# A change to a kernel

A Trainium2 kernel in Tile for eight cores. Each change is traced through the code before it is run; then its result is given, and at the end why.

## The inputs

From the reference program:

~~~python
kernel_name = 'mk_vit_tower_d1_tok_img4096_r4_a9e5e8'
~~~

The reference program's inputs, by name, type and shape, before any split over the cores:

~~~text
x: bfloat16 [32, 64, 64, 2]
L0_tok_A_abslog: bfloat16 [64, 64]
L0_tok_A_phase: bfloat16 [64, 64]
L0_attn_Wq: bfloat16 [1024, 4096]
L0_attn_Wk: bfloat16 [1024, 1024]
L0_attn_Wv: bfloat16 [1024, 1024]
L0_attn_Wo: bfloat16 [4096, 1024]
L0_ffn_gate_w: bfloat16 [8, 1024]
L0_ffn_base_w: bfloat16 [1024, 1024]
L0_ffn_base_b: bfloat16 [1024]
L0_ffn_lora_A: bfloat16 [8, 16, 1024]
L0_ffn_lora_B: bfloat16 [8, 1024, 16]
~~~

## The kernel

This version passes the check below.

~~~python
import math
import ml_dtypes
import numpy as np
from concourse import mybir
from concourse.kernels.custom_comms.mesh import tile_mesh_alltoall_device
from concourse.kernels.custom_comms.operand import get_peer_info
from concourse.libnrt import PhysicalAddress, logical_to_physical_core_id
BF = mybir.dt.bfloat16
F32 = mybir.dt.float32
ALU = mybir.AluOpType
ACT = mybir.ActivationFunctionType
AX = mybir.AxisListType
GROUP = [list(range(8))]
CORES = ("core_a", "core_b", "hbm")
TWO_PI = 2.0 * math.pi
ROUND = 1.5 * 2.0**23
GCLAMP = 80.0
def input_shard_spec():
    return {
        "x": (None, CORES, None, None),
        "L0_tok_A_abslog": (CORES, None),
        "L0_tok_A_phase": (CORES, None),
    }
def _tables():
    p = np.arange(128)
    t = p % 64
    c = {}
    c["ident"] = np.eye(128)
    same = (p[:, None] // 64) == (p[None, :] // 64)
    tri = (t[:, None] <= t[None, :]).astype(np.float64) - (t[:, None] <= 31)
    c["tri"] = np.where(same, tri, 0.0)
    half = np.arange(64)
    inv = 1.0 / 10000.0 ** (2.0 * half / 128)
    fr = t[:, None] * inv[None, :]
    cos, sin = np.cos(fr), np.sin(fr)
    c["cosk"] = np.concatenate([cos, cos], 1)
    c["sink"] = np.concatenate([-sin, sin], 1)
    s = 1.0 / math.sqrt(128.0)
    c["cosq"] = c["cosk"] * s
    c["sinq"] = c["sink"] * s
    col = np.arange(64)
    valid = col[None, :] <= t[:, None]
    c["madd"] = np.tile(np.where(valid, 0.0, -1e30), (1, 4))
    c["m01"] = np.where(valid, 1.0, 0.0)
    c["ones"] = np.full((128, 128), 1.0 / 1024)
    names = ["ident", "tri", "cosk", "sink", "cosq", "sinq", "madd", "m01", "ones"]
    pos, at = {}, 0
    for n in names:
        pos[n] = (at, at + c[n].shape[1])
        at += c[n].shape[1]
    bf = np.concatenate([c[n] for n in names], 1).astype(ml_dtypes.bfloat16)
    main, fine = np.arange(128.0), 128.0 * np.arange(8)
    bm = np.zeros((8, 1152))
    for h in range(8):
        bm[h, 128 * h : 128 * h + 128] = main
        bm[h, 1024 + 16 * h : 1040 + 16 * h] = np.concatenate([fine, fine])
    bp = np.zeros((26, 1152))
    left = bm / TWO_PI
    for k in range(3):
        bp[8 * k : 8 * k + 8] = left.astype(ml_dtypes.bfloat16).astype(np.float64)
        left = left - bp[8 * k : 8 * k + 8]
    quarter = np.tile(np.repeat([0.25, 0.5], 8), 8)
    bp[24] = np.concatenate([np.full(1024, 0.25), quarter])
    bp[25] = np.concatenate([np.zeros(1024), quarter + 0.25])
    half = np.zeros((2, 128))
    half[0, 0:64] = half[1, 64:128] = 1.0
    return bf, pos, *(a.astype(ml_dtypes.bfloat16) for a in (half, bm, bp))
def kernel(tc, ins, outs):
    nc = tc.nc
    out = outs[0]
    bf_np, pos, half_np, bm_np, bp_np = _tables()
    cb_d = nc.inline_tensor(bf_np, name="cb_table")
    bm_d = nc.inline_tensor(bm_np, name="bm_table")
    bp_d = nc.inline_tensor(bp_np, name="bp_table")
    half_d = nc.inline_tensor(half_np, name="half_table")
    x_d, al_d, ph_d = ins["x"], ins["L0_tok_A_abslog"], ins["L0_tok_A_phase"]
    wq_d, wk_d, wv_d, wo_d = (ins["L0_attn_W" + n] for n in "qkvo")
    gw_d, bw_d, bb_d = ins["L0_ffn_gate_w"], ins["L0_ffn_base_w"], ins["L0_ffn_base_b"]
    la_d, lb_d = ins["L0_ffn_lora_A"], ins["L0_ffn_lora_B"]
    V, S, G, T = nc.vector, nc.scalar, nc.gpsimd, nc.tensor
    def after(inst, *earlier):
        for e in earlier:
            tc.add_manual_dep(
                inst.ins,
                e.ins.name,
                mybir.DependencyInfo(mybir.DependencyClass.NoSync, mybir.DependencyReason.DATA),
                reason="engine order",
            )
        return inst
    with tc.sbuf_pool(name="main", bufs=1) as mp, tc.psum_pool(name="ps", bufs=1) as pp:
        def bank(tag, bufs=1, dt=F32):
            return pp.tile([128, 512 if dt == F32 else 1024], dt, tag=tag, bufs=bufs, name=tag)
        mm_ps = lambda name="mm": bank("mm", 2)
        tr_ps = lambda name="tr": bank("tr", 1, BF)
        sa_ps = lambda name="sa": bank("sa")
        pt_ps = lambda name="pt": bank("pt")
        ot_ps = lambda name="ot": bank("ot")
        ac_ps = lambda name="ac": bank("ac", 2)
        NLE = "natural_log_exp_and_others"
        ring = tc.sbuf_pool(name="ring", bufs=5)
        wp = ring.__enter__()
        tokp = tc.sbuf_pool(name="tokp", bufs=1)
        kp = tokp.__enter__()
        NID = 128
        cb = mp.tile([128, bf_np.shape[1]], BF, name="cb")
        alm = kp.tile([8, 2, 64], BF, name="alm")
        alp = kp.tile([26, 2, 64], BF, name="alp")
        bm = kp.tile([8, 1152], BF, name="bm")
        bp = kp.tile([26, 1152], BF, name="bp")
        xs = kp.tile([128, 2, 128], BF, name="xs")
        for k in range(3):
            nc.sync.dma_start(out=alp[8 * k : 8 * k + 8], in_=ph_d[:, :].unsqueeze(1).broadcast_to([8, 2, 64]))
        nc.scalar.dma_start(out=bp[:], in_=bp_d[:, :])
        nc.scalar.dma_start(out=alp[24:26].rearrange("h d n -> h (d n)"), in_=half_d[:, :])
        nc.sync.dma_start(out=alm[:], in_=al_d[:, :].unsqueeze(1).broadcast_to([8, 2, 64]))
        nc.scalar.dma_start(out=bm[:], in_=bm_d[:, :])
        idt = mp.tile([128, 128], BF, name="idt")
        nc.scalar.dma_start(out=idt[:], in_=cb_d[:, 0:NID])
        S.preload_act_table_set(NLE)
        nc.sync.dma_start(
            out=xs[:], in_=x_d[:, :, :, :].rearrange("(a c) h n r -> (c h) a (n r)", a=2)
        )
        cst = {n: cb[:, a:b] for n, (a, b) in pos.items()}
        ident = idt[:]
        if True:
            def wchunk(src, gate=None, pool=None, tag="w"):
                w = (pool or wp).tile([128, 4096], BF, tag=tag, name=tag)
                v = w[:].rearrange("p (a n) -> p a n", a=src.shape[1])
                if gate is not None:
                    G.tensor_copy(w[0:1, 0:1], gate)
                nc.sync.dma_start(out=v, in_=src)
                return v
            rows = lambda d, n: d[n * 512 : (n + 1) * 512, :].rearrange("(k p) n -> p k n", p=128)
            cols = lambda d, n: d[:, n * 512 : (n + 1) * 512].rearrange("(k p) n -> p k n", p=128)
            bw = [wchunk(rows(bw_d, n)) for n in range(2)]
            nc.sync.dma_start(out=cb[:], in_=cb_d[:, :])
            la = mp.tile([128, 1024], BF, name="la")
            nc.sync.dma_start(out=la[:], in_=la_d[:, :, :].rearrange("e r d -> (e r) d"))
            gw = mp.tile([8, 1024], BF, name="gw")
            nc.sync.dma_start(out=gw[:], in_=gw_d[:, :])
            lb = kp.tile([128, 8, 8, 16], BF, name="lb")
            nc.sync.dma_start(out=lb[:], in_=lb_d[:, :, :].rearrange("e (p k) r -> p e k r", k=8))
            bias = mp.tile([1, 1024], BF, name="bias")
            nc.sync.dma_start(out=bias[:], in_=bb_d[:].unsqueeze(0))
            wk = [wchunk(cols(wk_d, 0))]
            lbk = mp.tile([128, 8, 8, 16], BF, name="lbk")
            G.tensor_copy(lbk[:].rearrange("p k e r -> p e k r"), lb[:])
            aps = ot_ps("aps")
            def outer(w, c0, c1, ps):
                a, t = ((alm, bm), (alp, bp))[w]
                T.matmul(ps, lhsT=a[:].rearrange("h d n -> h (d n)"), rhs=t[:, c0:c1], start=True, stop=True)
                return ps
            for w, a in enumerate((alm, alp)):
                T.matmul(
                    aps[:, 8 * w : 8 * w + 8],
                    lhsT=a[0:8].rearrange("h d n -> h (d n)"),
                    rhs=ident[0:8, 0:8],
                    start=True,
                    stop=True,
                )
            angj_ps, magj_ps = (outer(w, 1024, 1152, aps[:, 128 + 128 * w : 256 + 128 * w]) for w in (1, 0))
            ang_ps = [outer(1, 512 * i, 512 * i + 512, mm_ps()[:]) for i in range(2)]
            mag_ps = [outer(0, 512 * i, 512 * i + 512, ac_ps()[:]) for i in range(2)]
            ang = kp.tile([128, 2, 512], F32, name="ang")
            mag = kp.tile([128, 2, 512], F32, name="mag")
            tab = kp.tile([128, 8, 128], BF, name="tab")
            fj = kp.tile([128, 3, 128], F32, name="fj")
            tv = tab[:].rearrange("p (i h) k -> p i (h k)", i=2)
            sm = kp.tile([128, 12, 2, 8], F32, name="sm")
            apt = kp.tile([128, 2, 8], F32, name="apt")
            s3 = lambda k: sm[:, k]
            def frac(y, r):
                V.tensor_scalar(r, y, ROUND, ROUND, op0=ALU.add, op1=ALU.subtract)
                return V.tensor_tensor(r, y, r, op=ALU.subtract)
            V.tensor_copy(apt[:], aps[:, 0:16].rearrange("p (w h) -> p w h", w=2))
            eA = kp.tile([128, 8], F32, name="eA")
            exps = [S.activation(fj[:, 2], magj_ps, ACT.Exp), S.activation(eA[:], apt[:, 0], ACT.Exp)]
            for i in range(2):
                exps.append(S.activation(mag[:, i], mag_ps[i], ACT.Exp))
            V.tensor_scalar(s3(1)[:, 0], apt[:, 1], 1.0 / TWO_PI, 0.25, op0=ALU.mult, op1=ALU.add)
            V.tensor_scalar(s3(1)[:, 1], apt[:, 1], 1.0 / TWO_PI, None, op0=ALU.mult)
            frac(s3(1), s3(0))
            frac(angj_ps, fj[:, 1])
            sins = [after(S.activation(fj[:, 1], fj[:, 1], ACT.Sin, scale=TWO_PI), *exps)]
            sins.append(after(S.activation(s3(2), s3(0), ACT.Sin, scale=TWO_PI), *exps))
            for i in range(2):
                frac(ang_ps[i], ang[:, i])
                sins.append(after(S.activation(ang[:, i], ang[:, i], ACT.Sin, scale=TWO_PI), *exps))
                G.tensor_tensor(tv[:, i], mag[:, i], ang[:, i], op=ALU.mult)
            nle = after(S.preload_act_table_set(NLE), *sins)
            V.tensor_scalar(s3(3)[:, 1], s3(0)[:, 1], TWO_PI, None, op0=ALU.mult)
            V.tensor_copy(s3(3)[:, 0], apt[:, 0])
            V.tensor_tensor(s3(4), s3(3), s3(3), op=ALU.mult)
            V.tensor_tensor(s3(5)[:, 0], s3(4)[:, 0], s3(4)[:, 1], op=ALU.add)
            V.reciprocal(s3(5)[:, 1], s3(5)[:, 0])
            V.scalar_tensor_tensor(
                s3(6), s3(3), 2.0, s3(5)[:, 1].unsqueeze(1).broadcast_to([128, 2, 8]), op0=ALU.mult, op1=ALU.mult
            )
            b2 = lambda ap: ap.unsqueeze(1).broadcast_to([128, 2, 8])
            V.tensor_tensor(s3(7), s3(2), b2(eA[:]), op=ALU.mult)
            V.tensor_scalar(s3(7)[:, 0], s3(7)[:, 0], -1.0, None, op0=ALU.add)
            V.tensor_tensor(s3(8), s3(7), b2(s3(6)[:, 0]), op=ALU.mult)
            V.tensor_tensor(s3(9), s3(7), b2(s3(6)[:, 1]), op=ALU.mult)
            V.tensor_tensor(s3(10)[:, 0], s3(8)[:, 0], s3(9)[:, 1], op=ALU.add)
            V.tensor_tensor(s3(10)[:, 1], s3(8)[:, 1], s3(9)[:, 0], op=ALU.subtract)
            xd = kp.tile([128, 2, 2, 2, 64], BF, name="xd")
            for r in range(2):
                src = xs[:].rearrange("p a (n r) -> p a r n", r=2)[:, :, r, :]
                G.tensor_copy(xd[:, r], src.unsqueeze(2).broadcast_to([128, 2, 2, 64]))
            cr = bank("pt")
            for r in range(2):
                for a in range(2):
                    k = (2 * r + a) * 128
                    T.matmul(
                        cr[:, k : k + 128],
                        lhsT=xd[:, r, a].rearrange("p d n -> p (d n)"),
                        rhs=ident,
                        start=True,
                        stop=True,
                    )
            crs = kp.tile([128, 2, 8, 32], BF, name="crs")
            for r in range(2):
                after(S.copy(crs[:, r], cr[:, 256 * r : 256 * r + 256].rearrange("p (c h) -> p h c", h=8)), sins[1])
            pq = kp.tile([128, 3, 8, 2, 8], F32, name="pq")
            pab = kp.tile([128, 2, 8, 8], BF, name="pab")
            w1 = kp.tile([128, 8, 8, 32], BF, name="w1")
            w2 = kp.tile([128, 8, 8, 32], BF, name="w2")
            send = kp.tile([128, 8, 256], BF, name="send")
            sv = send[:].rearrange("p s (h j c) -> p h j s c", h=8, j=8)
            V.tensor_tensor(pq[:, 2].rearrange("p h w j -> p (h w j)"), fj[:, 1], fj[:, 2], op=ALU.mult)
            t2 = pq[:, 2].rearrange("p h w j -> p h (w j)")
            for k in range(2):
                V.tensor_tensor(
                    pq[:, k].rearrange("p h w j -> p h (w j)"),
                    t2,
                    s3(10)[:, k].unsqueeze(2).broadcast_to([128, 8, 16]),
                    op=ALU.mult,
                )
            V.tensor_tensor(pab[:, 0], pq[:, 0, :, 0], pq[:, 1, :, 1], op=ALU.add)
            V.tensor_tensor(pab[:, 1], pq[:, 0, :, 1], pq[:, 1, :, 0], op=ALU.subtract)
            for h0, h1, k, eng in ((0, 4, 0, V), (0, 4, 1, V), (4, 6, 1, G), (4, 6, 0, V), (6, 8, 1, G), (6, 8, 0, V)):
                n = h1 - h0
                eng.tensor_tensor(
                    (w1, w2)[k][:, h0:h1],
                    crs[:, k, h0:h1].unsqueeze(2).broadcast_to([128, n, 8, 32]),
                    pab[:, k, h0:h1].unsqueeze(3).broadcast_to([128, n, 8, 32]),
                    op=ALU.mult,
                )
            for q in range(4):
                hp = (mm_ps, mm_ps, ot_ps, sa_ps)[q]()
                for k in range(2):
                    h = 2 * q + k
                    o = hp[:, 256 * k : 256 * k + 256]
                    for i, w in enumerate((w1, w2)):
                        last = T.matmul(o, lhsT=tab[:, h], rhs=w[:, h].rearrange("p j c -> p (j c)"), start=i == 0, stop=i == 1)
                    i4 = o.rearrange("p (j s c) -> p j s c", j=8, s=8)
                    (S.copy if q < 2 else V.tensor_copy)(sv[:, h], i4)
            rec = mp.tile([128, 8, 256], BF, name="rec")
            def keep_warm(src, n):
                ps = bank("pt")
                for _ in range(n):
                    T.matmul(ps[:, 0:256], lhsT=ident, rhs=src, start=True, stop=True)
            keep_warm(send[:, 0], 8)
            tile_mesh_alltoall_device(tc, rec[:], send[:], replica_groups=GROUP)
            rv = rec[:].rearrange("p r (h j c) -> p (r h) j c", h=8, j=8)
            rj = rec[:].rearrange("p r (h j c) -> p j (r h) c", h=8, j=8)
            stat = sa_ps("stat")
            mu = stat[:, 0:256].rearrange("p (h c) -> p h c", c=4)
            sq = mp.tile([128, 2, 8, 128], BF, name="sq")
            hT = mp.tile([128, 8, 4, 64], BF, name="hT")
            hc = mp.tile([128, 8, 4, 64], BF, name="hc")
            rstd = mp.tile([128, 2], F32, name="rstd")
            epst = mp.tile([128, 1], F32, name="epst")
            V.memset(epst[:], 1e-5)
            for j in range(8):
                mean = T.matmul(mu, lhsT=cst["ones"], rhs=rj[:, j], start=j == 0, stop=j == 7)
            var = ot_ps("var")
            for tt in range(2):
                cs = slice(2 * tt, 2 * tt + 2)
                for j in range(0, 8, 4):
                    V.tensor_tensor(
                        hc[:, j : j + 4, cs, :].rearrange("p j c h -> p j h c"),
                        rj[:, j : j + 4, :, cs],
                        mu[:, :, cs].unsqueeze(1).broadcast_to([128, 4, 64, 2]),
                        op=ALU.subtract,
                    )
                S.square(sq[:, tt], hc[:, :, cs, :].rearrange("p j c h -> p j (c h)"))
            def variance(tt):
                v = var[:, tt : tt + 1]
                for j in range(8):
                    T.matmul(v, lhsT=sq[:, tt, j, :], rhs=cst["ones"][:, 0:1], start=j == 0, stop=j == 7)
                after(S.activation(rstd[:, tt : tt + 1], v, ACT.Ln, bias=epst[:]), nle)
                S.activation(rstd[:, tt : tt + 1], rstd[:, tt : tt + 1], ACT.Exp, scale=-0.5)
            wt_ps = lambda: pp.tile([128, 1024], BF, tag="ac", bufs=2, name="wt")
            baseT = mp.tile([128, 8, 1024], BF, name="baseT")
            for i in range(2):
                for j in range(0, 8, 2):
                    t = wt_ps()
                    for k in range(2):
                        for o in range(4):
                            turn = T.transpose(
                                t[:, (4 * k + o) * 128 : (4 * k + o) * 128 + 128],
                                bw[i][:, o, (j + k) * 128 : (j + k) * 128 + 128],
                                ident,
                            )
                            if 4 * i + j // 2 > 1:
                                after(turn, last if 4 * i + j // 2 < 5 else mean)
                    S.copy(baseT[:, j : j + 2, 512 * i : 512 * i + 512], t[:].rearrange("p (j o) -> p j o", j=2))
            xl = lambda j, tt: hc[:, j, 2 * tt : 2 * tt + 2, :].rearrange("p c h -> p (c h)")
            gate = rec[0:1, 0, 0:1]
            one = mp.tile([1, 128], BF, name="one")
            V.memset(one[:], 1.0)
            wv = [wchunk(cols(wv_d, 0), gate)]
            wqs = [wchunk(cols(wq_d, g), gate) for g in range(2)]
            wk.append(wchunk(cols(wk_d, 1), gate))
            for j in range(8):
                G.tensor_copy(hT[:, j].rearrange("p c h -> p h c"), rj[:, j])
            tokp.__exit__(None, None, None)
            wop = tc.sbuf_pool(name="wop", bufs=1, reuse_waits="tile")
            wo_pool = wop.__enter__()
            workp = tc.sbuf_pool(name="workp", bufs=1, reuse_waits="tile")
            kw = workp.__enter__()
            def proj(ps, w, tt):
                for j in range(8):
                    T.matmul(ps[:], lhsT=xl(j, tt), rhs=w[:, j, :], start=j == 0, stop=j == 7)
            def bc(ap, n):
                return ap.unsqueeze(1).broadcast_to([128, n, 128])
            def rope(dst, src, cos, sin, tmp, eng):
                V.tensor_tensor(dst, src, bc(cos, 4), op=ALU.mult)
                V.tensor_tensor(
                    tmp.rearrange("p h (w d) -> p h w d", w=2),
                    src.rearrange("p h (w d) -> p h w d", w=2)[:, :, ::-1, :],
                    sin.rearrange("p (w d) -> p w d", w=2).unsqueeze(1).broadcast_to([128, 4, 2, 64]),
                    op=ALU.mult,
                )
                eng.tensor_tensor(dst, dst, tmp, op=ALU.add)
            def work(shape, dt, name, bufs=2):
                return kw.tile(shape, dt, tag=name, bufs=bufs, name=name)
            Vn = mp.tile([128, 2, 1024], BF, name="Vn")
            kT = mp.tile([128, 8, 2, 2, 128], BF, name="kT")
            eG = mp.tile([128, 2, 1024], BF, name="eG")
            b4 = lambda ap, n: ap.unsqueeze(2).broadcast_to([128, 4, n])
            def scaled(ps, tt):
                qb = work([128, 4, 128], BF, "qb", 4)
                S.mul(qb[:].rearrange("p h d -> p (h d)"), ps[:], rstd[:, tt : tt + 1])
                return qb
            def feature_softmax(qb):
                nm = work([128, 4], F32, "nm", 4)
                Z = work([128, 4], F32, "Z", 4)
                rZ = work([128, 4], F32, "rZ", 4)
                E = work([128, 4, 128], BF, "E", 3)
                V.tensor_reduce(nm[:], qb[:], axis=AX.X, op=ALU.max, negate=True)
                for h in range(4):
                    S.activation(E[:, h, :], qb[:, h, :], ACT.Exp, bias=nm[:, h : h + 1], accum_out=Z[:, h : h + 1])
                V.reciprocal(rZ[:], Z[:])
                G.tensor_tensor(E[:], E[:], b4(rZ[:], 128), op=ALU.mult)
                return E
            def keys(n, tr):
                kbs = []
                for tt in range(2):
                    ps = mm_ps("kps")
                    proj(ps, wk[n], tt)
                    if n == 0:
                        variance(tt)
                    kbs.append(scaled(ps, tt))
                values(n)
                for tt, kb in enumerate(kbs):
                    E = feature_softmax(kb)
                    kb2 = kb[:].rearrange("p h d -> p (h d)")
                    kf = work([128, 512], F32, "kf", 1)
                    na = work([128, 512], BF, "na", 1)
                    V.scalar_tensor_tensor(na[:], kb2, -1.0, kb2, op0=ALU.mult, op1=ALU.max)
                    S.activation(kf[:], na[:], ACT.Exp, scale=-1.0)
                    S.activation(kf[:], kf[:], ACT.Ln, bias=1.0)
                    gg = work([128, 512], BF, "gg", 1)
                    V.scalar_tensor_tensor(gg[:], kb2, 0.0, kf[:], op0=ALU.min, op1=ALU.subtract)
                    gp = sa_ps("gp")
                    T.matmul(gp[:], lhsT=cst["tri"], rhs=gg[:], start=True, stop=True)
                    gc = work([128, 512], F32, "gc", 1)
                    V.tensor_scalar(gc[:], gp[:], GCLAMP * 16, -GCLAMP * 16, op0=ALU.min, op1=ALU.max)
                    S.activation(eG[:, tt, n * 512 : n * 512 + 512], gc[:], ACT.Exp, scale=1.0 / 16)
                    en = work([128, 4, 128], BF, "en", 1)
                    S.activation(en[:].rearrange("p h d -> p (h d)"), gc[:], ACT.Exp, scale=-1.0 / 16)
                    kt = work([128, 8, 128], BF, "qr", 3)
                    tmp = work([128, 4, 128], BF, "tmp", 2)
                    V.tensor_tensor(kt[:, 4:8, :], E[:], en[:], op=ALU.mult)
                    rope(kt[:, 0:4, :], kb[:], cst["cosk"], cst["sink"], tmp[:], G)
                    t = tr()
                    for h in range(8):
                        T.transpose(t[:, h * 128 : h * 128 + 128], kt[:, h, :], ident)
                    V.tensor_copy(
                        kT[:, 4 * n : 4 * n + 4, :, tt, :],
                        t[:].rearrange("p (w h s) -> p h w s", w=2, h=4),
                    )
            def values(n):
                for tt in range(2):
                    ps = mm_ps("vps")
                    proj(ps, wv[n], tt)
                    if n == 0:
                        V.tensor_scalar(Vn[:, tt, 0:512], ps[:], rstd[:, tt : tt + 1], None, op0=ALU.mult)
                    else:
                        S.mul(Vn[:, tt, 512:1024], ps[:], rstd[:, tt : tt + 1])
            keys(0, wt_ps)
            laT = mp.tile([128, 8, 136], BF, name="laT")
            t = wt_ps()
            for j in range(8):
                T.transpose(t[:, j * 128 : j * 128 + 128], la[:, j * 128 : j * 128 + 128], ident)
            S.copy(laT[:, :, 0:128], t[:].rearrange("p (j e) -> p j e", j=8))
            t = wt_ps()
            for j in range(8):
                T.transpose(t[:, j * 8 : j * 8 + 8], gw[:, j * 128 : j * 128 + 128], ident[0:8, 0:8])
            S.copy(laT[:, :, 128:136], t[:, 0:64].rearrange("p (j e) -> p j e", j=8))
            lbT = mp.tile([128, 1024], BF, name="lbT")
            t = wt_ps()
            for j in range(8):
                T.transpose(t[:, j * 128 : j * 128 + 128], lbk[:, j].rearrange("p e r -> p (e r)"), ident)
            S.mul(lbT[:].rearrange("p (d k) -> p k d", k=8), t[:].rearrange("p (k d) -> p k d", k=8), 2.0)
            oT = mp.tile([128, 32, 2, 64], BF, name="oT")
            wo = []
            acc0 = [ac_ps(), ac_ps()]
            def resid(acc, tt):
                for n in range(2):
                    for j in range(4):
                        T.matmul(
                            acc[n][:, j * 128 : j * 128 + 128],
                            lhsT=hT[:, 4 * n + j, 2 * tt : 2 * tt + 2, :].rearrange("p c h -> p (c h)"),
                            rhs=ident,
                            start=j == 0,
                            stop=False,
                            skip_group_check=True,
                        )
            def outproj(acc, o, g):
                for k in range(4):
                    for n in range(2):
                        T.matmul(
                            acc[n][:],
                            lhsT=o[:, k].rearrange("p c t -> p (c t)"),
                            rhs=wo[g][:, k, n * 512 : n * 512 + 512],
                            start=False,
                            stop=g == 7 and k == 3,
                            skip_group_check=True,
                        )
            resid(acc0, 0)
            LAST = 5
            order = [(g, tt) for g in range(LAST) for tt in range(2)]
            order += [(g, tt) for tt in range(2) for g in range(LAST, 8)]
            for g, tt in order:
                if (g, tt) == (2, 0):
                    keys(1, tr_ps)
                if len(wo) == g:
                    if g == 0:
                        wv.append(wchunk(cols(wv_d, 1)))
                    if g < 6:
                        wqs.append(wchunk(cols(wq_d, g + 2)))
                    wo.append(wchunk(rows(wo_d, g), None, wo_pool, "wo%d" % g))
                if True:
                    ps = mm_ps("qps")
                    proj(ps, wqs[g], tt)
                    qb = scaled(ps, tt)
                    E = feature_softmax(qb)
                    qr = work([128, 8, 128], BF, "qr", 3)
                    tmp = work([128, 4, 128], BF, "tmp", 2)
                    V.tensor_tensor(
                        qr[:, 4:8, :], E[:], bc(eG[:, tt, g * 128 : g * 128 + 128], 4), op=ALU.mult
                    )
                    rope(qr[:, 0:4, :], qb[:], cst["cosq"], cst["sinq"], tmp[:], G)
                    t = tr_ps()
                    for h in range(8):
                        T.transpose(t[:, h * 128 : h * 128 + 128], qr[:, h, :], ident)
                    qT = work([128, 2, 2, 4, 64], BF, "qT", 2)
                    t5 = t[:].rearrange("p (w h c s) -> p w c h s", w=2, h=4, c=2)
                    for w in range(2):
                        V.tensor_copy(qT[:, w], t5[:, w])
                    sa = sa_ps()
                    T.matmul(sa[:, 0:256], lhsT=ident, rhs=cst["madd"], start=True, stop=False, skip_group_check=True)
                    for w in range(2):
                        for c in range(2):
                            for pr in range(2):
                                k = w * 256 + (pr * 2 + c) * 64
                                T.matmul(
                                    sa[:, k : k + 64],
                                    lhsT=qT[:, w, c, 2 * pr : 2 * pr + 2, :].rearrange("p h s -> p (h s)"),
                                    rhs=kT[:, g, w, tt, 64 * c : 64 * c + 64],
                                    start=False,
                                    stop=True,
                                    skip_group_check=True,
                                )
                    s4 = sa[:, 0:256].rearrange("p (k s) -> p k s", k=4)
                    a4 = sa[:, 256:512].rearrange("p (k s) -> p k s", k=4)
                    ns = work([128, 4], F32, "ns", 4)
                    Zs = work([128, 4], F32, "Zs", 4)
                    rs = work([128, 4], F32, "rs", 4)
                    P = work([128, 4, 64], BF, "P", 2)
                    M = work([128, 4, 64], BF, "M", 2)
                    V.tensor_reduce(ns[:], s4, axis=AX.X, op=ALU.max, negate=True)
                    for k in range(4):
                        S.activation(P[:, k, :], s4[:, k, :], ACT.Exp, bias=ns[:, k : k + 1], accum_out=Zs[:, k : k + 1])
                    V.scalar_tensor_tensor(
                        M[:], a4, 3e38, cst["m01"].unsqueeze(1).broadcast_to([128, 4, 64]), op0=ALU.min, op1=ALU.mult
                    )
                    V.reciprocal(rs[:], Zs[:])
                    G.tensor_tensor(P[:], P[:], b4(rs[:], 64), op=ALU.mult)
                    V.tensor_tensor(M[:], M[:], P[:], op=ALU.add)
                    ot = [ot_ps()[:, 0:256], pt_ps()[:]]
                    pt = ot[1][:, 0:128].bitcast(BF)
                    ot[1] = ot[1][:, 256:512]
                    for pr in range(2):
                        T.transpose(
                            pt[:, pr * 128 : pr * 128 + 128], M[:, 2 * pr : 2 * pr + 2].rearrange("p c s -> p (c s)"), ident
                        )
                    MT = work([128, 256], BF, "MT", 2)
                    V.tensor_copy(MT[:], pt)
                    for c in range(2):
                        T.matmul(
                            ot[c],
                            lhsT=Vn[64 * c : 64 * c + 64, tt, g * 128 : g * 128 + 128],
                            rhs=MT[64 * c : 64 * c + 64, :],
                            start=True,
                            stop=True,
                        )
                    ov = work([128, 4, 2, 64], BF, "ov", 3)[:] if tt == 0 else oT[:, 4 * g : 4 * g + 4]
                    for c in range(2):
                        S.mul(ov[:, :, c, :], ot[c].rearrange("p (h t) -> p h t", h=4), 0.5)
                    if tt == 0:
                        outproj(acc0, ov, g)
            workp.__exit__(None, None, None)
            workp = tc.sbuf_pool(name="workf", bufs=1, reuse_waits="tile")
            kw = workp.__enter__()
            x2T = kw.tile([128, 2, 8, 128], BF, name="x2T")
            pieces = [(tt, n) for tt in range(2) for n in range(2)]
            fos = [kw.tile([128, 1024], BF, name="fo%d" % tt) for tt in range(2)]
            def norm(tt, acc):
                st = work([128, 2, 6], F32, "st", 2)
                for n in range(2):
                    V.bn_stats(st[:, n, :], acc[n][:])
                mv = work([128, 2], F32, "mv", 2)
                V.bn_aggr(mv[:], st[:])
                rs2 = work([128, 2], F32, "rs2", 2)
                S.activation(rs2[:, 0:1], mv[:, 1:2], ACT.Ln, bias=epst[:])
                S.activation(rs2[:, 0:1], rs2[:, 0:1], ACT.Exp, scale=-0.5)
                x2 = work([128, 1024], BF, "x2", 2)
                V.scalar_tensor_tensor(rs2[:, 1:2], mv[:, 0:1], -1.0, rs2[:, 0:1], op0=ALU.mult, op1=ALU.mult)
                V.tensor_scalar(x2[:, 0:512], acc[0][:], mv[:, 0:1], rs2[:, 0:1], op0=ALU.subtract, op1=ALU.mult)
                S.activation(x2[:, 512:1024], acc[1][:], ACT.Identity, scale=rs2[:, 0:1], bias=rs2[:, 1:2])
                t = tr_ps()
                for j in range(8):
                    T.transpose(t[:, j * 128 : j * 128 + 128], x2[:, j * 128 : j * 128 + 128], ident)
                xf = x2T[:, tt].rearrange("p j t -> p (j t)")
                V.tensor_copy(xf[:, 0:512], t[:, 0:512])
                S.copy(xf[:, 512:1024], t[:, 512:1024])
            def route(tt):
                lw = ot_ps("lw")
                for j in range(8):
                    T.matmul(lw[:, 0:136], lhsT=x2T[:, tt, j, :], rhs=laT[:, j, :], start=j == 0, stop=j == 7)
                lg = lw[:, 128:136]
                m8 = work([128, 8], F32, "m8", 2)
                V.max(m8[:], lg)
                nmx = work([128, 4], F32, "nmx", 2)
                V.tensor_scalar(nmx[:, 0:1], m8[:, 0:1], -1.0, None, op0=ALU.mult)
                S.activation(nmx[:, 2:4], m8[:, 0:2], ACT.Exp, bias=nmx[:, 0:1], accum_out=nmx[:, 1:2])
                ex = work([128, 8], F32, "ex", 2)
                S.activation(ex[:], lg, ACT.Exp, bias=nmx[:, 0:1])
                sel = work([128, 8], F32, "sel", 2)
                V.tensor_scalar(sel[:], lg, m8[:, 1:2], None, op0=ALU.is_ge)
                V.reciprocal(nmx[:, 0:1], nmx[:, 1:2])
                wz = work([128, 8], F32, "wz", 2)
                V.scalar_tensor_tensor(wz[:], ex[:], nmx[:, 0:1], sel[:], op0=ALU.mult, op1=ALU.mult)
                low = work([128, 8, 16], BF, "low", 2)
                V.tensor_tensor(
                    low[:], lw[:, 0:128].rearrange("p (e r) -> p e r", e=8), wz[:].unsqueeze(2).broadcast_to([128, 8, 16]), op=ALU.mult
                )
                t = pt_ps()[:].bitcast(BF)
                T.transpose(t[:, 0:128], low[:].rearrange("p e r -> p (e r)"), ident)
                lowT = work([128, 128], BF, "lowT", 2)
                V.tensor_copy(lowT[:], t[:, 0:128])
                return lowT
            def ffn(tt, n, acc, lowT):
                cs = slice(n * 512, n * 512 + 512)
                mm = lambda l, r, stop=False: T.matmul(acc[n][:], lhsT=l, rhs=r, start=False, stop=stop, skip_group_check=True)
                for j in range(8):
                    mm(x2T[:, tt, j, :], baseT[:, j, cs])
                mm(one[:], bias[:, cs])
                mm(lowT[:], lbT[:, cs], True)
                (V.tensor_copy if n == 0 else S.copy)(fos[tt][:, cs], acc[n][:])
            norm(0, acc0)
            low0 = route(0)
            ffn(0, 0, acc0, low0)
            acc1 = [mm_ps(), mm_ps()]
            resid(acc1, 1)
            for g in range(8):
                outproj(acc1, oT[:, 4 * g : 4 * g + 4], g)
            norm(1, acc1)
            ffn(0, 1, acc0, low0)
            low1 = route(1)
            for n in range(2):
                ffn(1, n, acc1, low1)
            every = [wp.tile([128, 7, 512], BF, tag="w", name="every") for _ in pieces]
            oview = lambda tt, n: out[:, :, n * 512 : n * 512 + 512].rearrange("(r t c) h d -> t (c h) r d", r=8, t=2)[tt]
            with tc.collective(replica_groups=GROUP, shared_outs=[e[:] for e in every], sems=len(pieces)) as cc:
                for arm in tc.SwitchCoreId([mybir.EngineType.Pool, mybir.EngineType.SP]):
                    rank = arm.logical % 8
                    base = arm.logical - rank
                    at = lambda r: PhysicalAddress.from_phys(
                        logical_to_physical_core_id(base + r, arm.node_id_4), node_id=arm.node_id_4
                    )
                    if rank:
                        to = get_peer_info(arm.pa, at(0))
                        for (tt, n), e, sem in zip(pieces, every, cc.sems):
                            cc.remote_dma(
                                e[:, rank - 1, :],
                                fos[tt][:, n * 512 : n * 512 + 512],
                                remote_sem=sem,
                                pid=to.peer_pid,
                                routing_id=to.peer_routing_id,
                                dma_engine_mask=to.peer_dma_mask,
                            )
                    else:
                        cc.wait_entry_barrier(synchronizes=[e[:] for e in every])
                        total = sum(get_peer_info(at(r), at(0)).peer_dma_mask.bit_count() for r in range(1, 8))
                        for e, sem in zip(every, cc.sems):
                            cc.wait_inc(sem, total, acquire=[e[:]])
                        for (tt, n), e in zip(pieces, every):
                            nc.sync.dma_start(out=oview(tt, n)[:, 0, :], in_=fos[tt][:, n * 512 : n * 512 + 512])
                            nc.sync.dma_start(out=oview(tt, n)[:, 1:8, :], in_=e[:])
        workp.__exit__(None, None, None)
        wop.__exit__(None, None, None)
        ring.__exit__(None, None, None)
~~~

## The check

Each version is built for the chip and then run in the instruction-level simulator with its race detector on. The run must end, and the outputs must be finite and agree with the reference within bounds. A version can fail by a data race, a semaphore race, a deadlock, NaN or inf, wrong values, a read of memory that it has not written, or a refusal by the build. The simulator fills memory that was never written with NaN and refuses most reads of bytes that still belong to an earlier tile. Tile gives a tile its slot at its first write; tiles of one tag take their slots in the order in which the code first writes them, while other ready work may be reordered; a deadlock over slots is found when the kernel is built.

## Change 1, to the kernel above

~~~diff
--- before.py
+++ after.py
@@ -64,14 +64,16 @@
     bp[25] = np.concatenate([np.zeros(1024), quarter + 0.25])
     half = np.zeros((2, 128))
     half[0, 0:64] = half[1, 64:128] = 1.0
-    return bf, pos, *(a.astype(ml_dtypes.bfloat16) for a in (half, bm, bp))
+    bmp = np.zeros((26, 2304))
+    bmp[0:8, 0:1152] = bm
+    bmp[:, 1152:2304] = bp
+    return bf, pos, half.astype(ml_dtypes.bfloat16), bmp.astype(ml_dtypes.bfloat16)
 def kernel(tc, ins, outs):
     nc = tc.nc
     out = outs[0]
-    bf_np, pos, half_np, bm_np, bp_np = _tables()
+    bf_np, pos, half_np, bmp_np = _tables()
     cb_d = nc.inline_tensor(bf_np, name="cb_table")
-    bm_d = nc.inline_tensor(bm_np, name="bm_table")
-    bp_d = nc.inline_tensor(bp_np, name="bp_table")
+    bmp_d = nc.inline_tensor(bmp_np, name="bmp_table")
     half_d = nc.inline_tensor(half_np, name="half_table")
     x_d, al_d, ph_d = ins["x"], ins["L0_tok_A_abslog"], ins["L0_tok_A_phase"]
     wq_d, wk_d, wv_d, wo_d = (ins["L0_attn_W" + n] for n in "qkvo")
@@ -105,18 +107,19 @@
         cb = mp.tile([128, bf_np.shape[1]], BF, name="cb")
         alm = kp.tile([8, 2, 64], BF, name="alm")
         alp = kp.tile([26, 2, 64], BF, name="alp")
-        bm = kp.tile([8, 1152], BF, name="bm")
-        bp = kp.tile([26, 1152], BF, name="bp")
+        bmp = kp.tile([26, 2304], BF, name="bmp")
+        ph3 = kp.tile([24, 64], BF, name="ph3")
         xs = kp.tile([128, 2, 128], BF, name="xs")
-        for k in range(3):
-            nc.sync.dma_start(out=alp[8 * k : 8 * k + 8], in_=ph_d[:, :].unsqueeze(1).broadcast_to([8, 2, 64]))
-        nc.scalar.dma_start(out=bp[:], in_=bp_d[:, :])
+        idt = mp.tile([128, 128], BF, name="idt")
+        nc.scalar.dma_start(out=bmp[:], in_=bmp_d[:, :])
+        nc.sync.dma_start(
+            out=ph3[:].rearrange("(k h) n -> k h n", k=3), in_=ph_d[:, :].unsqueeze(0).broadcast_to([3, 8, 64])
+        )
+        V.tensor_copy(alp[0:24], ph3[:].unsqueeze(1).broadcast_to([24, 2, 64]))
         nc.scalar.dma_start(out=alp[24:26].rearrange("h d n -> h (d n)"), in_=half_d[:, :])
         nc.sync.dma_start(out=alm[:], in_=al_d[:, :].unsqueeze(1).broadcast_to([8, 2, 64]))
-        nc.scalar.dma_start(out=bm[:], in_=bm_d[:, :])
-        idt = mp.tile([128, 128], BF, name="idt")
-        nc.scalar.dma_start(out=idt[:], in_=cb_d[:, 0:NID])
         S.preload_act_table_set(NLE)
+        nc.sync.dma_start(out=idt[:], in_=cb_d[:, 0:NID])
         nc.sync.dma_start(
             out=xs[:], in_=x_d[:, :, :, :].rearrange("(a c) h n r -> (c h) a (n r)", a=2)
         )
@@ -147,7 +150,7 @@
             G.tensor_copy(lbk[:].rearrange("p k e r -> p e k r"), lb[:])
             aps = ot_ps("aps")
             def outer(w, c0, c1, ps):
-                a, t = ((alm, bm), (alp, bp))[w]
+                a, t = ((alm, bmp[0:8, 0:1152]), (alp, bmp[:, 1152:2304]))[w]
                 T.matmul(ps, lhsT=a[:].rearrange("h d n -> h (d n)"), rhs=t[:, c0:c1], start=True, stop=True)
                 return ps
             for w, a in enumerate((alm, alp)):
@@ -452,7 +455,7 @@
                         wv.append(wchunk(cols(wv_d, 1)))
                     if g < 6:
                         wqs.append(wchunk(cols(wq_d, g + 2)))
-                    wo.append(wchunk(rows(wo_d, g), None, wo_pool, "wo%d" % g))
+                    wo.append(wchunk(rows(wo_d, g), None if g else gate, wo_pool, "wo%d" % g))
                 if True:
                     ps = mm_ps("qps")
                     proj(ps, wqs[g], tt)
~~~

### Trace

1. Hunks in order.
 - `_tables`: `bm` and `bp` go into one array `bmp` of (26, 2304).
 - Names: one inline tensor `bmp_d` replaces `bm_d` and `bp_d`.
 - Loads: tile `bmp` [26, 2304] replaces `bm` and `bp`. New tile `ph3` [24, 64] is filled by one DMA instead of three into `alp`. A new VectorE copy goes from `ph3` to `alp[0:24]`. The `idt` load moves from the scalar queue to sync.
 - `outer`: the right operands become slices of `bmp`.
 - `wo`: chunk 0 gets `gate`, hence a GpSimd copy ahead of its DMA.

2. Table contents. `bmp[0:8, 0:1152] = bm` and `bmp[:, 1152:2304] = bp` are copied after `bp` has all 26 rows, since `bp[25]` is set above. The bf16 conversion is per element, so the values match the old tables. Rows 8 to 25 of the left half are zeros, and the DMA writes them too. The return gives four values and `kernel` unpacks four. This closes.

3. `outer`. For w = 0 the operands are `alm` with 8 partitions and `bmp[0:8, 0:1152]`. With c0 = 0, c1 = 512 the right side is [8, 512]; with 1024:1152 it is [8, 128]. For w = 1 they are `alp` with 26 partitions and `bmp[:, 1152:2304]`, and the slice 1024:1152 ends at column 2304. Both operands start at partition 0 and each output fits its 2 KiB bank. The indices close.

4. Space. The old pair took 2304 + 2304 bytes a partition and `bmp` takes 4608. `ph3` adds 128 bytes. The growth is small and lies in `tokp`, which closes before `wop` and `workp` open.

5. `idt` on sync. It is written by one DMA and first read as `ident[0:8, 0:8]` by a matmul. Tile orders that read after the DMA on either queue. Moving its allocation up the code changes no access. This closes.

6. Gate on `wo0`. `gate` is `rec[0:1, 0, 0:1]`, in pool `main`, written by the all-to-all and not released here. `G.tensor_copy(w[0:1, 0:1], gate)` is SBUF to SBUF, one bf16 element, legal on GpSimd. The DMA then overwrites the element, a WAW that Tile tracks. Does the copy's slot wait form a cycle? The `wop` space follows `tokp`; its tiles are released by reads issued before or independent of `wo0`: the token matmuls, `G.tensor_copy(lbk...)`, and the table work. None needs `wo0`. The copies for g = 1 to 7 are absent as before. No cycle appears.

7. The new `alp` fill. `V.tensor_copy(alp[0:24], ...)` takes `ph3[:].unsqueeze(1).broadcast_to([24, 2, 64])`: start partition 0, 24 partitions, a zero step over the middle dim, bf16. The copy is legal. `alp[24:26]` comes from `half_d` on disjoint partitions. The readers are the matmuls with `a[0:8]` and with all 26 rows. So the question moves to who writes each of the 24 rows of `ph3`.

8. The `ph3` DMA. The destination is `ph3[:].rearrange("(k h) n -> k h n", k=3)`. Its steps are: k, 8 rows, count 3; h, 1 row, count 8; n, 1 element, count 64. The source is `ph_d[:, :].unsqueeze(0).broadcast_to([3, 8, 64])`, with k at step 0. Read flat, the target of (k, h, n) is partition 8k + h, and all 24 rows would be covered. Is that the way the DMA addresses SBUF? The Trainium skill, "DMA: Bandwidth & Descriptors", says that an SBUF-side DMA pattern whose non-leading dim steps whole partitions builds and runs but mis-addresses: the partition comes from dim 0 only and later steps are applied inside that partition's row. Here h is a non-leading dim and steps one whole partition.

9. Could the two dims fold into one of 24 partitions? By its steps alone the destination could, since h's 1 row × 8 equals k's 8 rows. The source cannot: k has step 0 and h has step 64, so there is no single step over 24. The two sides must be walked with the same three loops, so the printed pattern keeps h as a later dim. The exemption on that page is for a destination walked through a shape register, and this is a static pattern.

10. Running it by that rule, with a row of 64 elements.
 - k = 0, h = 0: partition 0, elements 0 to 63, correct.
 - k = 0, h = 1: partition 0, elements 64 to 127, past `ph3`'s 128 bytes and into what is allocated behind it.
 - k = 1, h = 0: partition 8, correct. h = 7: partition 8, elements 448 to 511, outside.
 - k = 2 ends likewise on partition 16.

 Rows 0, 8 and 16 are written; rows 1 to 7, 9 to 15 and 17 to 23 are not.

11. What meets it first. `V.tensor_copy(alp[0:24], ph3...)` is the first reader and it reads all 24 rows. Twenty-one of them hold bytes that no instruction wrote; the simulator holds NaN there. The removed loop `alp[8 * k : 8 * k + 8]` had only the partition dim stepping rows, so it had no such hazard. The seven stray runs a partition would also land in neighbours of `ph3`, such as another tile of `tokp`, depending on the allocation.

12. The other loads. `lb`, `xs` and the chunks keep their partitions in dim 0 on the SBUF side, with any blocking on the DRAM side. The `alm` load, `out=alm[:]`, steps partitions in dim 0 only. The fault is limited to `ph3`.

13. Weighing. The table merge, the moved load and the gate all close. The deciding access is the three-dim `ph3` destination. If the simulator read it flat, every row would be covered and nothing else in the diff would fail, so some doubt remains about where the rule is enforced. By the stated DMA rule the fault is met on every schedule: the VectorE copy reads unwritten rows before any later value forms. The forecast is a read of never-written memory, or of out-of-tile bytes, at `ph3`.

Verdict before the run: it reads memory that it has not written, or goes out of bounds (chance of passing: 42 in 100).

### Result

The version read memory that it had not written, or went out of bounds.

~~~text
concourse.bass_interp.WorkerFailure: Worker process crashed during simulation: 1 (exit code 1), 2 (exit code 1), 3 (exit code 1), 4 (exit code 1), 5 (exit code 1), 6 (exit code 1), 7 (exit code 1), 8 (exit code 1)
Worker 1 raised ValueError: ph3_110: access pattern [[512, 3], [1, 512]] at element offset 0, with 2-byte elements, spans bytes [0, 1024) of each partition, counted from the tensor's first byte there, but the tensor's bytes there are [0, 128). On trn2 a run past the end does not wrap into the next partition: it lands on whatever is allocated after the tensor in the same one. Keep the access inside the tensor, or allocate one tensor that covers the whole range
(The other workers' errors are in this exception's `raised`, and on stderr.)
~~~

## Trying a fix

Steps 8 and 10 found it: in `ph3_110`'s pattern [[512, 3], [1, 512]], h and n are folded into one run of 8 × 64 elements, 1024 bytes against 128. Every destination must step partitions in dim 0 only; three eight-row loads do, and keep `ph3` and its copy.

~~~diff
--- before.py
+++ after.py
@@ -113,7 +113,6 @@
         idt = mp.tile([128, 128], BF, name="idt")
         nc.scalar.dma_start(out=bmp[:], in_=bmp_d[:, :])
-        nc.sync.dma_start(
-            out=ph3[:].rearrange("(k h) n -> k h n", k=3), in_=ph_d[:, :].unsqueeze(0).broadcast_to([3, 8, 64])
-        )
+        for k in range(3):
+            nc.sync.dma_start(out=ph3[8 * k : 8 * k + 8], in_=ph_d[:, :])
         V.tensor_copy(alp[0:24], ph3[:].unsqueeze(1).broadcast_to([24, 2, 64]))
         nc.scalar.dma_start(out=alp[24:26].rearrange("h d n -> h (d n)"), in_=half_d[:, :])
~~~

Each load now walks 8 partitions of 64 elements, 128 bytes a row, inside `ph3`, and the three cover rows 0 to 23 before the VectorE copy reads them. No tile grows. The table slices close by their indices. The remaining risk is the gate on `wo0`, whose GpSimd copy waits for `rec` and for the space of `tokp`; nothing either needs depends on `wo0`, so a pass is likely. Chance of passing: 88 in 100.

The patched version passed the check.

The run confirms that the three eight-row loads stay inside `ph3`, and that the merged tables, the moved `idt` load and the gate on `wo0` pass along with them; no run tested those hunks alone, and the patched version was not run on a chip. The patch cures the fault and gives up the single load of the phases. "Every destination" is too wide: the rule concerns SBUF-side patterns, a source's as well as a destination's, and exempts a destination walked through a shape register; a DRAM destination is outside it. No other printed load shows the slip.

## Why change 1 failed

The rule that decides the case is in the Trainium skill's "DMA: Bandwidth & Descriptors": a partition is taken from dim 0 only, and later steps run on inside it. The message reports its consequence, a run past the tensor's bytes in each partition. Before the change each load into `alp[8 * k : 8 * k + 8]` stepped partitions in dim 0 alone, and its later dims stayed within a row of `alp`.

A chip would be harmed (not run): by that page such a DMA runs and puts data in unrelated SBUF bytes, leaving 21 of the 24 rows of `ph3` unfilled.

The trace in hindsight. The forecast was right. Steps 8 and 10 decided it.

Step 11 is false in its answer to "What meets it first". The VectorE copy is the first reader of `ph3`, but the message refuses the DMA's own access before any read of NaN. Step 13 repeats the error in "the VectorE copy reads unwritten rows before any later value forms"; its other wording, "out-of-tile bytes", is what the run reported. Step 9 is false in "The two sides must be walked with the same three loops": the message shows two dims, since h and n fold into one run. Its point that k and h cannot fold into 24 partitions stands.

Step 6 reaches a true end, but its "No cycle appears" rests on a summary of `tokp` readers that leaves out the all-to-all's read of `send`. The patched version keeps the gate and passes, which settles that doubt.

The doubt in step 13 about a flat reading is settled: the simulator takes partitions from dim 0 only.

To carry over. When several DMAs into SBUF are merged into one, list the steps of each static destination pattern and check that only dim 0 steps partitions and that the later dims' span fits the tensor's bytes in one partition. An SBUF source needs the same check.
